# Gated complex-decay sequence mixing followed by top-2 mixture-of-experts feed-forward

A Trainium2 kernel in raw Bass, and a series of changes to it. Each change is traced through the code, then its result is given.

`dispatch` walks `NG` = 4 groups of `GT` = 8 token tiles: it normalises tokens, computes routing logits, picks two experts per token, scatters weighted rows to `rows_dram`, and mixes and gates the sequence into `gated`. `experts` then runs 72 row tiles through the expert weights in `ew` and adds the results to the residual. Most matmul operands are split into a high and a low float32r part, the high part by the Scalar engine and the low part by the Vector engine, or by Pool for the first two experts. Each engine runs its own program, and counting semaphores such as `u_lo_done`, `gated_done`, `xt_lo_done`, `w_lo_done` and `row_done` order the engines. PSUM banks, `ew_raw`, `xn` and `rows` are reused between groups, so many of the waits protect a reuse and not only a value.

## The inputs

The reference program's inputs, by name, type and shape:

~~~text
L0_attn_x: float32 [16, 256, 128]
L0_attn_W_re0: float32 [128, 64]
L0_attn_b_re0: float32 [64]
L0_attn_W_im0: float32 [128, 64]
L0_attn_b_im0: float32 [64]
L0_attn_W_re1: float32 [128, 64]
L0_attn_b_re1: float32 [64]
L0_attn_W_im1: float32 [128, 64]
L0_attn_b_im1: float32 [64]
L0_attn_W_gate: float32 [128, 128]
L0_attn_b_gate: float32 [128]
L0_ffn_Wg: float32 [128, 8]
L0_ffn_bg: float32 [8]
L0_ffn_W1: float32 [8, 128, 512]
L0_ffn_W2: float32 [8, 512, 128]
L0_ffn_W3: float32 [8, 128, 512]
~~~

## The kernel

This version passes the check below. Parts that the changes do not touch are left out, as marked.

~~~python
from contextlib import ExitStack
import numpy as np
import concourse.bass as bass
import concourse.mybir as mybir
F32 = mybir.dt.float32
F32R = mybir.dt.float32r
BF16 = mybir.dt.bfloat16
I32 = mybir.dt.int32
U32 = mybir.dt.uint32
ALU = mybir.AluOpType
ACT = mybir.ActivationFunctionType
X = mybir.AxisListType.X
P = 128
B, S, D = 16, 256, 128
TOK = B * S
NT = TOK // P
E, K, HID = 8, 2, 512
NC = HID // P
SC = 2
DP = D // SC
UW = 2 * SC * DP
GT = 8
NG = NT // GT
GB = GT // 2
HT4 = GT // 2
ROW = D + 1
REG = TOK + P
IDLE = E * REG
J = K * TOK // P + E
TURN = 8
TURNS = J // TURN
CT = 4
CHUNKS = NT // CT
PART = NT // (TURNS - 1)
EC = 3 * NC
EW = EC * P
DUMP = K * TOK
EPS = 1e-5
LOWEST = -3.0e38
R_VALS = np.linspace(0.999, 0.9, SC)
TH_VALS = np.linspace(0.01, 1.0, SC)
def mixing_tables():
    blocks = np.zeros((P, SC, 2, 2, P), np.float64)
    sums = np.zeros((2, SC, S), np.float64)
    lag = np.arange(P)[None, :] - np.arange(P)[:, None]
    for i in range(SC):
        a = complex(np.complex64(float(R_VALS[i]) * np.exp(1j * float(TH_VALS[i]))))
        powers = float(np.float32(1.0 - float(R_VALS[i]))) * np.exp(np.log(a) * np.arange(S))
        for part, f in enumerate((powers.real, -powers.imag)):
            blocks[:, i, part, 0] = np.where(lag >= 0, f[np.maximum(lag, 0)], 0.0)
            blocks[:, i, part, 1] = f[lag + P]
            sums[part, i] = np.cumsum(f)
    return blocks.reshape(P, -1).astype(np.float32), sums.reshape(2, -1).astype(np.float32)
def build(nc, x, w_re0, b_re0, w_im0, b_im0, w_re1, b_re1, w_im1, b_im1, w_gate, b_gate,
          w_g, b_g, w1, w2, w3, mix, mix_sums, out):
    rows_dram = nc.dram_tensor("rows_dram", (IDLE + P, ROW), F32).ap()
    y_dram = nc.dram_tensor("y_dram", (K * TOK, D), F32).ap()
    xn_dram = nc.dram_tensor("xn_dram", (TOK, D), F32).ap()
# ... lines 59 to 63 left out
    with ctx:
        def keep(name, shape, dt):
            return ctx.enter_context(nc.sbuf_tensor(name, shape, dt))
        def sem(name):
            return ctx.enter_context(nc.semaphore(name))
# ... lines 69 to 72 left out
        banks = [ctx.enter_context(nc.psum_tensor(f"bank{i}", [P, 512], F32)) for i in range(8)]
# ... lines 74 to 78 left out
def dispatch(nc, sem, banks, ident, ew, gated, plan, rows_dram, xn_tiles, x_tiles,
             w_proj, b_proj, w_gate, b_gate, w_g, b_g, w1, w2, w3, mix, mix_sums):
    ctx = ExitStack()
    with ctx:
        def sb(name, shape, dt):
            return ctx.enter_context(nc.sbuf_tensor(name, shape, dt))
        PW = UW + E
# ... lines 86 to 155 left out
        PAIRS = (2, 3, 0, 1)
# ... lines 157 to 175 left out
        gate_ready, tanh_done = sem("gate_ready"), sem("tanh_done")
        tanh_ready, gated_done = sem("tanh_ready"), sem("gated_done")
        route, wg_split = sem("route"), sem("wg_split")
        gap_done, exp_done, weight_done = sem("gap_done"), sem("exp_done"), sem("weight_done")
# ... lines 180 to 186 left out
        FIRST = 2
        N_CONSTS = 8
        block = ctx.enter_context(nc.Block())
        @block.sync
        def _(sp):
            def tokens(q):
                if q > 1:
                    sp.wait_ge(xn_done, (q - 1) * GT)
                sp.dma_start(x_in_sb[:, q % 2], x_tiles[:, q * GT:(q + 1) * GT, :]).then_inc(x_in[q % 2], 16)
            def weights(e):
                j = e % 2
                if e >= FIRST + 2:
                    sp.wait_ge(w_lo_done, e - 1 - FIRST)
                elif e >= 2:
                    sp.wait_ge(w_lo_first, e - 1)
                for m, w in enumerate((w1, w3)):
                    sp.dma_start(ew_raw[:, j, m * HID:(m + 1) * HID], w[e]).then_inc(w_in[j], 16)
                sp.dma_start(ew_raw[:, j, 2 * HID:EW].rearrange("p (c d) -> p c d", c=NC),
                             w2[e].rearrange("(c p) d -> p c d", p=P)).then_inc(w_in[j], 16)
# ... lines 206 to 228 left out
            starts = nc.values_load_multi_w_load_instructions(
                plan[0:1, 2 * J:2 * J + E], engines=[mybir.EngineType.SP], min_val=0, max_val=IDLE - P,
                skip_runtime_bounds_check_because="a count of rows is at most TOK")[1]
            for start in starts:
                sp.dma_start(rows_dram[bass.ds(start, P), :], pad_row[:]).then_inc(pad_out, 16)
# ... lines 234 to 237 left out
        def _(pool):
# ... lines 239 to 243 left out
            def inverse_deviation(q):
                pool.wait_ge(var_done, q + 1)
                if q:
                    pool.wait_ge(xn_done, q * GT)
                pool.tensor_tensor(rstd[:], var_eps[:], half_power[:], ALU.pow).then_inc(rstd_done, 1)
# ... lines 249 to 261 left out
            pool.memset(keep_sum[:, :, 0:1], 0.0).then_inc(made, 1)
            pool.iota(dest[:], [[TOK, K], [1, GT]], base=0, channel_multiplier=NT,
                      allow_small_or_imprecise_dtypes=True).then_inc(made, 1)
            pool.iota(steps[:], [[1, J]], base=0, channel_multiplier=0,
                      allow_small_or_imprecise_dtypes=True).then_inc(made, 1)
            for e in range(FIRST):
                pool.wait_ge(w_hi_done, e + 1)
                pool.tensor_tensor(ew[:, e * EC:(e + 1) * EC, 1], ew_raw[:, e % 2].rearrange("p (c d) -> p c d", c=EC),
                                   ew[:, e * EC:(e + 1) * EC, 0].bitcast(F32), ALU.subtract
                                   ).then_inc(w_lo_first, 1)
            inverse_deviation(1)
            for q in range(NG):
                k = q % 2
                pool.wait_ge(idx_done, q + 1)
                pool.wait_ge(dest_done, q + 1)
                for n in range(K * GT):
                    i, slot = n // K, n % K
                    pool.wait_ge(row_done, q * K * GT + n + 1)
                    at = slot * GT + i
                    pool.indirect_dma_start(
                        out=rows_dram[:, :],
                        out_offset=bass.IndirectOffsetOnAxis(ap=slot_row[:, k, at:at + 1], axis=0),
                        in_=rows[:, k, at, :], in_offset=None).then_inc(sent[k], 16)
                    if n == 2 and q:
                        pool.wait_ge(sent[1 - k], 16 * K * GT * ((q + 1) // 2))
                        pool.sem_inc(groups_sent, 1)
                    if n == K * GT - 6 and q + 2 < NG:
                        inverse_deviation(q + 2)
            for k in range(2):
                pool.wait_ge(sent[k], 16 * K * GT * (NG // 2))
        @block.scalar
        def _(act):
            for n, w in enumerate(w_proj):
                act.dma_start(proj_raw[:, n * DP:(n + 1) * DP], w).then_inc(proj_in, 16)
            act.dma_start(proj_raw[:, UW:PW], w_g).then_inc(proj_in, 16)
            act.preload_act_table(ACT.Exp)
            act.dma_start(mix_raw, mix).then_inc(mix_in, 16)
            act.wait_ge(proj_in, 16 * 5)
            act.activation(route_hi_lo[:, 0:E], proj_raw[:, UW:PW], ACT.Copy).then_inc(split_hi, 1)
            act.activation(proj_hi[:], proj_raw[:, 0:UW], ACT.Copy).then_inc(split_hi, 1)
            def weights_hi(e):
                act.wait_ge(w_in[e % 2], (e // 2 + 1) * 48)
                act.activation(ew[:, e * EC:(e + 1) * EC, 0], ew_raw[:, e % 2].rearrange("p (c d) -> p c d", c=EC),
                               ACT.Copy).then_inc(w_hi_done, 1)
            def gate_tanh(q):
                for half in range(2):
                    act.wait_ge(gate_ready, q * 2 + half + 1)
                    if q == 0:
                        act.wait_ge(split_lo, 4)
                    act.activation(tanh_t[:, 2 * q + half], gate_bank[half][:], ACT.Tanh, scale=0.5, bias=gbias[:]
                                   ).then_inc(tanh_done, 1)
            def tokens_hi(q):
                for half in range(2):
                    act.wait_ge(xt_ready, q * 2 + half + 1)
                    act.activation(xt_hi[:, half], xt_bank[half][:], ACT.Copy).then_inc(xt_hi_done, 1)
            def h_out(q, tb):
                act.wait_ge(h_ready, q * 2 + tb + 1)
                if q and tb == 0:
                    act.wait_ge(gated_done, q * 2)
                act.activation(h[:].rearrange("p (b t) d -> p t b d", t=2)[:, tb],
                               h_bank[tb][:].rearrange("p (b d) -> p b d", b=GB), ACT.Copy
                               ).then_inc(h_done, 1)
            def h_hi(q):
                for half in range(2):
                    act.wait_ge(ht_ready, q * 2 + half + 1)
                    act.activation(ht_hi[:, half], ht_bank[half][:], ACT.Copy).then_inc(ht_hi_done, 1)
            def projection_hi(q, first, end):
                for n in range(first, end):
                    act.wait_ge(u_ready, q * (GT // 2) + n + 1)
                    p = PAIRS[n]
                    act.activation(u_hi[:, 2 * p:2 * p + 2], u_bank[p][:].rearrange("p (i d) -> p i d", i=2),
                                   ACT.Copy).then_inc(u_hi_done, 1)
            def weighted_rows(q, first, end):
                for n in range(first, end):
                    i, slot = n // K, n % K
                    act.activation(rows[:, q % 2, slot * GT + i, 0:D], xn[:, q % 2, i], ACT.Copy,
                                   scale=weight[:, slot, i:i + 1]).then_inc(row_done, 1)
            def setup():
                act.wait_ge(consts_in, 16 * N_CONSTS)
                act.activation(gate_hi[:], gate_raw, ACT.Copy).then_inc(split_hi, 1)
                act.wait_ge(made, 1)
                act.activation(ident_r[:], ident[:], ACT.Copy).then_inc(split_hi, 1)
                act.wait_ge(mix_in, 16)
                act.activation(mix_hi[:], mix_raw, ACT.Copy).then_inc(mix_hi_done, 1)
                act.wait_ge(hb_ready, 1)
                act.activation(h_bias_hi[:].rearrange("p t d -> p (t d)"), h_bank[0][:, 0:2 * D], ACT.Copy
                               ).then_inc(hb_hi_done, 1)
            for q in range(NG):
                tokens_hi(q)
                if q == 0:
                    setup()
                else:
                    weighted_rows(q - 1, 6 if q > 1 else 4, K * GT)
                weights_hi(2 * q)
                weights_hi(2 * q + 1)
                if q:
                    h_out(q - 1, 0)
                else:
                    projection_hi(0, 0, 2)
                act.wait_ge(gap_done, q + 1)
                act.activation(ratio[:], gap[:], ACT.Exp).then_inc(exp_done, 1)
                if q:
                    h_out(q - 1, 1)
                    h_hi(q - 1)
                else:
                    projection_hi(0, 2, GT // 2)
                act.wait_ge(weight_done, q * 2 + 2)
                if q > 1:
                    act.wait_ge(groups_sent, q - 1)
                weighted_rows(q, 0, 4)
                if q:
                    projection_hi(q, 0, 2)
                    weighted_rows(q, 4, 6)
                    gate_tanh(q - 1)
                    projection_hi(q, 2, GT // 2)
            weighted_rows(NG - 1, 6, K * GT)
            for tb in range(2):
                h_out(NG - 1, tb)
# ... lines 380 to 382 left out
        def _(dve):
            def statistics(q, first, end):
                if first == 0:
                    dve.wait_ge(x_in[q % 2], q // 2 * 16 + 16)
                for i in range(first, end):
                    dve.bn_stats(stats[:, i], x_in_sb[:, q % 2, i]).then_inc(stats_done, 1)
            def next_statistics(q, i):
                if q + 1 < NG:
                    statistics(q + 1, i, i + 1)
            def deviation(q):
                dve.wait_ge(stats_done, q * GT + GT)
                dve.sem_inc(stats_seen, 1)
                for i in range(GT):
                    dve.bn_aggr(moments[:, i], stats[:, i]).then_inc(moments_done, 1)
            def variance(q):
                dve.wait_ge(moments_done, q * GT + GT)
                dve.tensor_scalar(var_eps[:], moments[:, :, 1], EPS, None, ALU.add).then_inc(var_done, 1)
            def projection_lo(q, n):
                dve.wait_ge(u_hi_done, q * (GT // 2) + n + 1)
                p = PAIRS[n]
                dve.tensor_tensor(u_lo[:, 2 * p:2 * p + 2], u_bank[p][:].rearrange("p (i d) -> p i d", i=2),
                                  u_hi[:, 2 * p:2 * p + 2].bitcast(F32), ALU.subtract).then_inc(u_lo_done, 1)
            def weights_lo(e):
                if e < FIRST:
                    return
                dve.wait_ge(w_hi_done, e + 1)
                dve.tensor_tensor(ew[:, e * EC:(e + 1) * EC, 1], ew_raw[:, e % 2].rearrange("p (c d) -> p c d", c=EC),
                                  ew[:, e * EC:(e + 1) * EC, 0].bitcast(F32), ALU.subtract
                                  ).then_inc(w_lo_done, 1)
            def h_lo(q, half):
                dve.wait_ge(ht_hi_done, q * 2 + half + 1)
                dve.tensor_tensor(ht_lo[:, half], ht_bank[half][:], ht_hi[:, half].bitcast(F32),
                                  ALU.subtract).then_inc(ht_lo_done, 1)
            def gated_half(q, half):
                dve.wait_ge(tanh_ready, q * 2 + half + 1)
                dve.scalar_tensor_tensor(
                    out=gated[:, q * GT + half * HT4:q * GT + (half + 1) * HT4, :].rearrange("p i d -> p (i d)"),
                    in0=gate_bank[half][:], scalar=1.0,
                    in1=h[:, half * HT4:(half + 1) * HT4].rearrange("p i d -> p (i d)"),
                    op0=ALU.add, op1=ALU.mult).then_inc(gated_done, 1)
            chained = [0]
            def chain(ins):
                ins.then_inc(route, 1)
                chained[0] += 1
            def chain_wait():
                dve.wait_ge(route, chained[0])
            statistics(0, 0, GT)
            deviation(0)
            variance(0)
            for q in range(NG):
                k = q % 2
                dve.wait_ge(rstd_done, q + 1)
                if q > 1:
                    dve.wait_ge(xn_out[k], q // 2 * 16)
                    dve.wait_ge(row_done, (q - 1) * K * GT)
                for i in range(GT):
                    dve.tensor_scalar(xn[:, k, i], x_in_sb[:, k, i], moments[:, i, 0:1], rstd[:, i:i + 1],
                                      ALU.subtract, ALU.mult).then_inc(xn_done, 1)
                if q == 0:
                    dve.wait_ge(split_hi, 2)
                    dve.tensor_tensor(route_hi_lo[:, E:2 * E], proj_raw[:, UW:PW],
                                      route_hi_lo[:, 0:E].bitcast(F32), ALU.subtract).then_inc(split_lo, 1)
                    dve.tensor_tensor(proj_lo[:], proj_raw[:, 0:UW], proj_hi[:].bitcast(F32), ALU.subtract
                                      ).then_inc(split_lo, 1)
                else:
                    projection_lo(q - 1, 2)
                    if q > 1:
                        gated_half(q - 2, 1)
                for half in range(2):
                    dve.wait_ge(xt_hi_done, q * 2 + half + 1)
                    dve.tensor_tensor(xt_lo[:, half], xt_bank[half][:], xt_hi[:, half].bitcast(F32),
                                      ALU.subtract).then_inc(xt_lo_done, 1)
                if q:
                    projection_lo(q - 1, 3)
                if q > 1:
                    gated_half(q - 2, 0)
                if q == 0:
                    dve.wait_ge(consts_in, 16 * N_CONSTS)
                    dve.tensor_scalar(gbias[:], gbias_raw, 0.5, None, ALU.mult).then_inc(split_lo, 1)
                    dve.wait_ge(split_hi, 3)
                    dve.tensor_tensor(gate_lo[:], gate_raw, gate_hi[:].bitcast(F32), ALU.subtract
                                      ).then_inc(split_lo, 1)
                    dve.wait_ge(mix_hi_done, 1)
                    dve.tensor_tensor(mix_lo[:], mix_raw, mix_hi[:].bitcast(F32), ALU.subtract
                                      ).then_inc(mix_lo_done, 1)
                    dve.wait_ge(hb_hi_done, 1)
                    dve.tensor_tensor(h_bias_lo[:].rearrange("p t d -> p (t d)"), h_bank[0][:, 0:2 * D],
                                      h_bias_hi[:].rearrange("p t d -> p (t d)").bitcast(F32), ALU.subtract
                                      ).then_inc(hb_lo_done, 1)
                    dve.wait_ge(made, 8)
                dve.wait_ge(logits_ready, q + 1)
                parts = logits_at.rearrange("p (i s e) -> p s i e", s=2, e=E)
                dve.tensor_tensor(logits[:], parts[:, 0], g_bias[:].unsqueeze(1).broadcast_to([P, GT, E]), ALU.add
                                  ).then_inc(logits_done, 1)
                if q + 1 < NG:
                    statistics(q + 1, 0, 1)
                dve.wait_ge(logits_done, q * 2 + 1)
                dve.tensor_tensor(logits[:], parts[:, 1], logits[:], ALU.add).then_inc(logits_done, 1)
                dve.wait_ge(logits_done, q * 2 + 2)
                for s, l in enumerate((logits, logits2)):
# ... lines 483 to 504 left out
                    if s == 0:
                        chain(dve.scalar_tensor_tensor(out=logits2[:], in0=chosen[:, 0], scalar=LOWEST,
                                                       in1=logits[:], op0=ALU.mult, op1=ALU.add))
                        weights_lo(2 * q)
                        chain_wait()
                if q + 1 < NG:
# ... lines 511 to 524 left out
                dve.wait_ge(weight_done, q * 2 + 1)
                dve.tensor_tensor(weight[:, 1], ratio[:], weight[:, 0], ALU.mult).then_inc(weight_done, 1)
                if q > 1:
                    dve.wait_ge(groups_sent, q - 1)
                chain(dve.tensor_copy(rows[:, k, :, D].bitcast(U32), dest[:]))
                dve.wait_ge(pos_ready, q + 1)
                chain(dve.tensor_tensor(position[:], pos_at.rearrange("p (e i) -> p e i", e=E),
                                        region[:].unsqueeze(2).broadcast_to([P, E, GT]), ALU.add))
                chain_wait()
                dve.tensor_scalar(dest[:], dest[:], float(GT), None, ALU.add).then_inc(dest_done, 1)
                chain(dve.tensor_tensor(picked[:], chosen[:],
                                        position[:].rearrange("p e i -> p i e").unsqueeze(1)
                                        .broadcast_to([P, K, GT, E]), ALU.mult))
                dve.tensor_copy(mask[:, :, 0], prefix[:, :, GT]).then_inc(counts_in, 1)
                chain_wait()
                with nc.allow_low_precision(reason="a whole number below 2^24, summed in float32"):
                    dve.tensor_reduce(slot_row[:, k], picked[:].rearrange("p s i e -> p (s i) e"), X, ALU.add
                                      ).then_inc(idx_done, 1)
                if q:
                    h_lo(q - 1, 0)
                    h_lo(q - 1, 1)
                projection_lo(q, 0)
                projection_lo(q, 1)
                if q + 1 < NG:
                    weights_lo(2 * q + 1)
                dve.wait_ge(counts_in, q + 1)
            for half in (1, 0):
                gated_half(NG - 2, half)
            for n in (2, 3):
                projection_lo(NG - 1, n)
            done = [0]
            def then(ins):
                ins.then_inc(planning, 1)
                done[0] += 1
                dve.wait_ge(planning, done[0])
            dve.wait_ge(count_ready, 1)
            then(dve.tensor_copy(count[:], pos_at[0:1, 0:E]))
            then(dve.tensor_scalar(padded[:], count[:], float(P - 1), None, ALU.add))
            then(dve.tensor_scalar(tiles_i[:], padded[:], 7, None, ALU.arith_shift_right))
            then(dve.tensor_copy(tiles_f[:], tiles_i[:]))
            then(dve.tensor_tensor_scan(tile_end[:], keep_sum[0:1, 0, 1:E + 1], tiles_f[:], 0.0,
                                        ALU.mult, ALU.add))
            then(dve.tensor_scalar(jump[:], tiles_f[:], float(-P), float(REG), ALU.mult, ALU.add))
            then(dve.tensor_tensor(passed, steps[:].unsqueeze(2).broadcast_to([1, J, E]),
                                   tile_end[:].unsqueeze(1).broadcast_to([1, J, E]), ALU.is_ge))
            then(dve.tensor_tensor(jumped, passed, jump[:].unsqueeze(1).broadcast_to([1, J, E]),
                                   ALU.mult))
            then(dve.tensor_reduce(plan_f[:, 0], jumped, X, ALU.add))
            then(dve.tensor_reduce(plan_f[:, 1], passed, X, ALU.add))
            then(dve.scalar_tensor_tensor(out=plan_g, in0=steps[:], scalar=float(P), in1=plan_f[:, 0],
                                          op0=ALU.mult, op1=ALU.add))
            dve.tensor_scalar(plan[:, 0:J], plan_g, float(IDLE), None, ALU.min).then_inc(planned, 1)
            dve.tensor_scalar(plan[:, J:2 * J], plan_f[:, 1], float(E - 1), float(2 * EW), ALU.min, ALU.mult
                              ).then_inc(planned, 1)
            dve.tensor_tensor(plan[:, 2 * J:], count[:], region[0:1, :], ALU.add).then_inc(planned, 1)
            weights_lo(E - 1)
            for half in range(2):
                h_lo(NG - 1, half)
            for half in range(2):
                gated_half(NG - 1, half)
        @block.tensor
        def _(pe):
            def product(to, lhs, rhs, first=True, last=True):
                (a_hi, a_lo), (b_hi, b_lo) = lhs, rhs
                pe.matmul(to, a_hi, b_hi, start=first, stop=False, skip_group_check=True)
                pe.matmul(to, a_hi, b_lo, start=False, stop=False, skip_group_check=True)
                return pe.matmul(to, a_lo, b_hi, start=False, stop=last, skip_group_check=True)
            def mixing(q, tb):
                if q:
                    pe.wait_ge(gated_done, q * 2)
                to = h_bank[tb][:].rearrange("p (b d) -> p b d", b=GB)
                for n, b in enumerate((h_bias_hi, h_bias_lo)):
                    pe.matmul(to, ident_r[:], b[:, tb].unsqueeze(1).broadcast_to([P, GB, D]),
                              start=(n == 0), stop=False, skip_group_check=True)
                pe.wait_ge(u_lo_done, (q + 1) * (GT // 2))
                halves = [(0, 1), (1, 0)] if tb else [(0, 0)]
                for i in range(SC):
                    to = h_bank[tb][:].rearrange("p (b s c) -> p b s c", b=GB, s=SC)[:, :, i]
                    terms = [(src, blk, part) for src, blk in halves for part in range(2)]
                    for n, (src, blk, part) in enumerate(terms):
                        at = ((i * 2 + part) * 2 + blk) * P
                        col = (i * 2 + part) * DP
                        u = [t[:].rearrange("p (b t) c -> p t b c", t=2)[:, src, :, col:col + DP]
                             for t in (u_hi, u_lo)]
                        mm = product(to, (mix_hi[:, at:at + P], mix_lo[:, at:at + P]), u,
                                     False, n == len(terms) - 1)
                mm.then_inc(h_ready, 1)
            def tokens_t(q):
                for half in range(2):
                    pe.wait_ge(xn_done, q * GT + (half + 1) * HT4)
                    for i in range(HT4):
                        t = pe.transpose(xt_bank[half][:, i * P:(i + 1) * P], xn[:, q % 2, half * HT4 + i], ident[:])
                    t.then_inc(xt_ready, 1)
            def h_t(q):
                pe.wait_ge(h_done, q * 2 + 2)
                for half in range(2):
                    for i in range(HT4):
                        t = pe.transpose(ht_bank[half][:, i * P:(i + 1) * P], h[:, half * HT4 + i], ident[:])
                    t.then_inc(ht_ready, 1)
            def gate(q):
                if q + 1 < NG:
                    pe.wait_ge(idx_done, q + 2)
                else:
                    pe.wait_ge(planning, 1)
                for half in range(2):
                    pe.wait_ge(ht_lo_done, q * 2 + half + 1)
                    product(gate_bank[half][:], (gate_hi[:], gate_lo[:]), (ht_hi[:, half], ht_lo[:, half])
                            ).then_inc(gate_ready, 1)
            def tanh_back(q):
                for half in range(2):
                    pe.wait_ge(tanh_done, q * 2 + half + 1)
                    for i in range(HT4):
                        t = pe.transpose(gate_bank[half][:, i * P:(i + 1) * P], tanh_t[:, 2 * q + half, i * P:(i + 1) * P],
                                         ident[:])
                    t.then_inc(tanh_ready, 1)
            def projection(q, first, end):
                for n in range(first, end):
                    p = PAIRS[n]
                    for i in (2 * p, 2 * p + 1):
                        half, at = i // HT4, (i % HT4) * P
                        mm = product(u_bank[p][:, (i % 2) * UW:(i % 2 + 1) * UW],
                                     (xt_hi[:, half, at:at + P], xt_lo[:, half, at:at + P]),
                                     (proj_hi[:], proj_lo[:]))
                    mm.then_inc(u_ready, 1)
            def bias_of_h():
                pe.wait_ge(consts_in, 16 * N_CONSTS)
                for tb in range(2):
                    for i in range(SC):
                        mm = pe.matmul(h_bank[0][:, tb * D + i * DP:tb * D + (i + 1) * DP],
                                       sums[:, i * S + tb * P:i * S + (tb + 1) * P],
                                       pbias[:, i * DP:(i + 1) * DP], start=True, stop=True)
                mm.then_inc(hb_ready, 1)
                pe.wait_ge(split_lo, 2)
            pe.wait_ge(made, 1)
            for q in range(NG):
                tokens_t(q)
                if q == 0:
                    bias_of_h()
                if q:
                    pe.wait_ge(idx_done, q)
                if q > 1:
                    pe.wait_ge(gated_done, (q - 1) * 2 - 1)
                for i in range(GT):
                    half, at = i // HT4, (i % HT4) * P
                    pe.wait_ge(xt_lo_done, q * 2 + half + 1)
                    to = logits_at[:, 2 * i * E:2 * (i + 1) * E]
                    pe.matmul(to, xt_hi[:, half, at:at + P], route_hi_lo[:], start=True, stop=False,
                              skip_group_check=True)
                    mm = pe.matmul(to[:, 0:E], xt_lo[:, half, at:at + P], route_hi_lo[:, 0:E], start=False,
                                   stop=True, skip_group_check=True)
                mm.then_inc(logits_ready, 1)
                if q:
                    mixing(q - 1, 0)
                    mixing(q - 1, 1)
                else:
                    projection(q, 0, GT // 2)
                pe.wait_ge(prefix_done, q + 1)
                to = pos_at.rearrange("p (e i) -> p e i", e=E)
                pe.matmul(to, before[:], mask[:, :, 1:GT + 1], start=True, stop=False)
                pe.matmul(to, ones_bf[:], prefix[:, :, 0:GT], start=False, stop=True).then_inc(pos_ready, 1)
                if q:
                    h_t(q - 1)
                    projection(q, 0, 2)
                    gate(q - 1)
                    projection(q, 2, GT // 2)
# ... lines 690 to 695 left out
            pe.wait_ge(counts_in, NG)
            pe.wait_ge(gated_done, (NG - 1) * 2)
            pe.wait_ge(idx_done, NG)
            pe.matmul(pos_at[:, 0:E], ones_bf[:], mask[:, :, 0], start=True, stop=True).then_inc(count_ready, 1)
# ... lines 700 to 704 left out
def experts(nc, sem, banks, ident, ew, gated, plan, rows_dram, y_dram, x_tiles, xn_tiles,
            y_tiles, out_tiles):
    ctx = ExitStack()
    with ctx:
        def sb(name, shape, dt):
            return ctx.enter_context(nc.sbuf_tensor(name, shape, dt))
        row = sb("row", [P, TURN, ROW], F32)
        xt_hi = sb("row_t_hi", [P, 2, P], F32R)
        xt_lo = sb("row_t_lo", [P, 2, P], F32R)
# ... lines 714 to 716 left out
        ht_lo = sb("hid_t_lo", [P, 2, HID], F32R)
        y = sb("y", [P, TURN, D], F32)
        x_all = sb("x_all", [P, NT, D], F32)
        xn_all = sb("xn_all", [P, NT, D], F32)
        pair = sb("pair", [P, K, NT, D], F32)
        a_bank, c_bank, ht_bank = banks[0:2], banks[2:4], banks[4:6]
        xt_bank, y_bank = banks[6], banks[7]
        row_in = [sem(f"row_in{k}") for k in range(TURN)]
        y_out = [sem(f"y_out{k}") for k in range(TURN)]
        xt_ready, xt_hi_done, xt_lo_done = sem("e_xt_ready"), sem("e_xt_hi_done"), sem("e_xt_lo_done")
        a_ready, silu_done = sem("a_ready"), sem("silu_done")
# ... lines 728 to 735 left out
        def tiles(eng, turn, head=1):
            for g in range(head):
                turn(g)
            with eng.Fori(head, TURNS - 1) as g:
                turn(g)
            turn(TURNS - 1)
        def chunk_of(t, c):
            return t[:, c * CT:(c + 1) * CT, :].rearrange("p i d -> p (i d)")
        def has(j, back):
            return not isinstance(j, int) or 0 <= j - back < J
        def loaded(eng, first, count, most):
            return nc.values_load_multi_w_load_instructions(
                plan[0:1, bass.ds(first, count)], engines=[eng], min_val=0, max_val=most,
                skip_runtime_bounds_check_because="the plan is clamped to this range on the chip")[1]
        def load_pair(eng, c):
            eng.dma_start(pair[:, :, c * CT:(c + 1) * CT, :], y_tiles[:, :, c * CT:(c + 1) * CT, :]
                          ).then_inc(pair_in[c], 16)
        @block.sync
        def _(sp):
            def turn(g):
                starts = loaded(mybir.EngineType.SP, g * TURN, TURN, IDLE)
                for k in range(TURN):
                    if not isinstance(g, int) or g:
                        sp.wait_ge(y_out[k], g * 16)
                    sp.dma_start(row[:, k], rows_dram[bass.ds(starts[k], P), :]).then_inc(row_in[k], 16)
                    if k == TURN // 2 and (not isinstance(g, int) or g):
                        part = bass.ds(g * PART - PART, PART)
                        sp.dma_start(x_all[:, part, :], x_tiles[:, part, :]).then_inc(tail_in, 16)
                        sp.dma_start(xn_all[:, part, :], xn_tiles[:, part, :]).then_inc(tail_in, 16)
            tiles(sp, turn)
            for k in range(TURN):
                sp.wait_ge(y_out[k], 16 * TURNS)
            for c in range(0, CHUNKS, 2):
                load_pair(sp, c)
# ... lines 770 to 775 left out
        def _(pool):
            with pool.Fori(0, TURNS) as g:
                for k in range(TURN):
                    pool.wait_ge(y_done, g * TURN + k + 1)
                    pool.sem_inc(y_seen, 1)
                    pool.indirect_dma_start(
# ... lines 782 to 784 left out
                        bounds_check=DUMP - 1, oob_is_err=False).then_inc(y_out[k], 16)
            pool.wait_ge(tail_in, 32 * (TURNS - 1))
            for c in range(CHUNKS):
                pool.wait_ge(pair_in[c], 16)
# ... lines 789 to 791 left out
        def _(act):
# ... lines 793 to 795 left out
            def row_hi(j):
                act.wait_ge(xt_ready, j + 2)
                b = (k_of[0] + 1) % 2
                act.activation(xt_hi[:, b], xt_bank[:, 0:P], ACT.Copy).then_inc(xt_hi_done, 1)
            def hidden_hi(j):
                act.wait_ge(ht_ready, j + 2)
                b = (k_of[0] - 1) % 2
                act.activation(ht_hi[:, b], ht_bank[b][:], ACT.Copy).then_inc(ht_hi_done, 1)
            k_of = [-1]
            def turn(g):
                for k in range(TURN):
                    j = g * TURN + k
                    k_of[0] = k
                    if has(j, -1):
# ... lines 810 to 815 left out
            tiles(act, turn)
            k_of[0] = TURN
            hidden_hi(J)
            for k in range(TURN):
                act.wait_ge(y_out[k], 16 * TURNS)
            for c in range(1, CHUNKS, 2):
                load_pair(act, c)
# ... lines 823 to 826 left out
        def _(dve):
# ... lines 828 to 831 left out
            def row_lo(j, b):
                dve.wait_ge(xt_hi_done, j + 2)
                dve.tensor_tensor(xt_lo[:, b], xt_bank[:, 0:P], xt_hi[:, b].bitcast(F32), ALU.subtract
                                  ).then_inc(xt_lo_done, 1)
            def hidden_lo(j, b):
                dve.wait_ge(ht_hi_done, j + 2)
                dve.tensor_tensor(ht_lo[:, b], ht_bank[b][:], ht_hi[:, b].bitcast(F32), ALU.subtract
                                  ).then_inc(ht_lo_done, 1)
            def result(j, g, k):
                dve.wait_ge(y_ready, j + 2)
                if not isinstance(g, int) or g:
                    dve.wait_ge(y_out[k], g * 16)
                dve.tensor_reduce(y[:, k], y_bank[:, 0:2 * D].rearrange("p (a d) -> p d a", a=2), X, ALU.add
                                  ).then_inc(y_done, 1)
            def turn(g):
                for k in range(TURN):
                    j = g * TURN + k
                    if has(j, -1):
                        row_lo(j, (k + 1) % 2)
# ... lines 851 to 854 left out
                    if has(j, 2):
                        result(j, g if k >= 2 else g - 1, (k - 2) % TURN)
                    if has(j, 1):
                        hidden_lo(j, (k - 1) % 2)
            row_lo(-1, 0)
            tiles(dve, turn, head=2)
            result(J, TURNS - 1, TURN - 2)
            hidden_lo(J, (J - 1) % 2)
            result(J + 1, TURNS - 1, TURN - 1)
            def total(c):
                dve.wait_ge(part_sum_done, c + 1)
                dve.tensor_tensor(chunk_of(pair[:, 0], c), chunk_of(pair[:, 0], c), chunk_of(pair[:, 1], c), ALU.add
                                  ).then_inc(sum_done, 1)
            def finish(c):
                dve.wait_ge(silu2_done, c + 1)
                dve.scalar_tensor_tensor(out=chunk_of(pair[:, 0], c), in0=chunk_of(pair[:, 1], c), scalar=0.5,
                                         in1=chunk_of(gated, c), op0=ALU.mult, op1=ALU.mult).then_inc(prod_done, 1)
                dve.wait_ge(prod_done, c + 1)
                dve.tensor_tensor(chunk_of(pair[:, 0], c), chunk_of(pair[:, 0], c), chunk_of(x_all, c), ALU.add
                                  ).then_inc(res_done, 1)
# ... lines 875 to 880 left out
        def _(pe):
            pe.sem_inc(hid_done, 1)
            pe.sem_inc(ht_lo_done, 2)
            def transpose_row(g, k):
                pe.wait_ge(row_in[k], g * 16 + 16)
                pe.transpose(xt_bank[:, 0:P], row[:, k, 0:D], ident[:]).then_inc(xt_ready, 1)
            def chunk(col, c, part, n=1):
                at = bass.ds(col + (2 * c + part) * P, (2 * n - 1) * P) if n > 1 else None
                if n > 1:
                    w = flat[:, bass.ds(col + 2 * c * P + part * P, 2 * n * P)] if part == 0 else \
                        flat[:, bass.ds(col + 2 * c * P, 2 * n * P)]
                    return w.rearrange("p (c s d) -> p c s d", s=2, d=P)[:, :, part]
                return flat[:, bass.ds(col + 2 * c * P, 2 * P)]
            flat = ew[:].rearrange("p c s d -> p (c s d)")
            def up(b, col):
                for c, bank, ready in ((0, a_bank[b], a_ready), (NC, c_bank[b], c_ready)):
                    hi, lo = (chunk(col, c, part, NC) for part in range(2))
                    to = bank[:].rearrange("p (c d) -> p c d", c=NC)
                    pe.matmul(to, xt_hi[:, b], hi, start=True, stop=False)
                    pe.matmul(to, xt_lo[:, b], hi, start=False, stop=False)
                    pe.matmul(to, xt_hi[:, b], lo, start=False, stop=True).then_inc(ready, 1)
            def transpose_hidden(j, b):
                pe.wait_ge(hid_done, j + 1)
                for c in range(NC):
                    t = pe.transpose(ht_bank[b][:, c * P:(c + 1) * P], hid[:, b, c * P:(c + 1) * P], ident[:])
                t.then_inc(ht_ready, 1)
            def down(j, b, col):
                pe.wait_ge(ht_lo_done, j + 1)
                for c in range(NC):
                    w = chunk(col, 2 * NC + c, 0)
                    hi, lo = ht_hi[:, b, c * P:(c + 1) * P], ht_lo[:, b, c * P:(c + 1) * P]
                    pe.matmul(y_bank[:, 0:2 * D], hi, w, start=(c == 0), stop=False, skip_group_check=True)
                    mm = pe.matmul(y_bank[:, 0:D], lo, w[:, 0:D], start=False, stop=(c == NC - 1),
                                   skip_group_check=True)
                mm.then_inc(y_ready, 1)
            def turn(g):
                lead = 2 if not isinstance(g, int) or g else 0
                columns = loaded(mybir.EngineType.PE, g * TURN + (J - lead), TURN + lead, (E - 1) * 2 * EW)
                for k in range(TURN):
                    j = g * TURN + k
                    pe.wait_ge(xt_lo_done, j + 1)
                    if has(j, -1):
                        transpose_row(g if k < TURN - 1 else g + 1, (k + 1) % TURN)
                    up(k % 2, columns[k + lead])
                    if has(j, 1):
# ... lines 926 to 930 left out
            turn(0)
            with pe.Fori(1, TURNS - 1) as g:
                turn(g)
            columns = turn(TURNS - 1)
            transpose_hidden(J, (J - 1) % 2)
            down(J, (J - 2) % 2, columns[TURN])
            down(J + 1, (J - 1) % 2, columns[TURN + 1])
_INS = ["L0_attn_x", "L0_attn_W_re0", "L0_attn_b_re0", "L0_attn_W_im0", "L0_attn_b_im0", "L0_attn_W_re1",
        "L0_attn_b_re1", "L0_attn_W_im1", "L0_attn_b_im1", "L0_attn_W_gate", "L0_attn_b_gate", "L0_ffn_Wg",
        "L0_ffn_bg", "L0_ffn_W1", "L0_ffn_W2", "L0_ffn_W3"]
def kernel(**inputs):
# ... lines 942 to 947 left out
    args = [nc.dram_tensor(name, a.shape, mybir.dt.from_np(a.dtype), kind="ExternalInput").ap()
            for name, a in arrays.items()]
    args.append(nc.dram_tensor("out", (B, S, D), F32, kind="ExternalOutput").ap())
# ... lines 951 to 954 left out
~~~

## The check

Each version is built for the chip and then run in the instruction-level simulator with its race detector on. The run must end, and the outputs must be finite and agree with the reference within bounds. A version can fail by a data race (a PSUM bank conflict among them), a semaphore race, a deadlock, NaN or inf, wrong values, a read of memory that it has not written, or a refusal by the build. The simulator fills memory that was never written with NaN and refuses most reads of bytes that still belong to an earlier tile.

## Change 1, to the kernel above

~~~diff
--- before.py
+++ after.py
@@ -452,10 +452,6 @@
                     dve.wait_ge(xt_hi_done, q * 2 + half + 1)
                     dve.tensor_tensor(xt_lo[:, half], xt_bank[half][:], xt_hi[:, half].bitcast(F32),
                                       ALU.subtract).then_inc(xt_lo_done, 1)
-                if q:
-                    projection_lo(q - 1, 3)
-                if q > 1:
-                    gated_half(q - 2, 0)
                 if q == 0:
                     dve.wait_ge(consts_in, 16 * N_CONSTS)
                     dve.tensor_scalar(gbias[:], gbias_raw, 0.5, None, ALU.mult).then_inc(split_lo, 1)
@@ -548,7 +544,7 @@
                 if q + 1 < NG:
                     weights_lo(2 * q + 1)
                 dve.wait_ge(counts_in, q + 1)
-            for half in (1, 0):
+            for half in range(2):
                 gated_half(NG - 2, half)
             for n in (2, 3):
                 projection_lo(NG - 1, n)
~~~

The change removes `projection_lo(q - 1, 3)` and `gated_half(q - 2, 0)` from the Vector loop and runs the final `gated_half(NG - 2, half)` calls in ascending order. Two things are to be checked: whether `u_lo_done` reaches the `(q + 1) * (GT // 2)` that `mixing` waits for in every group, and whether `gated_done` reaches each awaited count with both halves of every group written to `gated`.

Each `projection_lo` call adds one to `u_lo_done`. Group 0 gets `projection_lo(q, 0)` and `projection_lo(q, 1)` in iteration 0 and `projection_lo(q - 1, 2)` in iteration 1, which makes 3. The next call on the Vector queue is `projection_lo(1, 0)`, and it stands behind `dve.wait_ge(pos_ready, q + 1)`, a wait for 2 in iteration 1.

On the Tensor engine, iteration 1 calls `mixing(q - 1, 0)`, which waits for `u_lo_done` at `(q + 1) * (GT // 2)` = 4. The matmul that raises `pos_ready` to 2 comes after both `mixing` calls on that queue. So the Tensor engine waits for 4 with the count at 3, the missing increment stands behind a wait for `pos_ready` 2 with that count at 1, and the matmul that would raise it stands behind the Tensor engine's wait.

`gated_done` has a second fault. Iterations 2 and 3 issue only `gated_half(q - 2, 1)`, so half 0 of groups 0 and 1 is never written to `gated`, and `mixing(1, 0)` in iteration 2 would want 2 against 1. Iteration 1 stops before that is reached.

Verdict: it deadlocks.

Result: the version deadlocked.

~~~text
DeadlockException: Deadlock detected!
simulate(): machine quiescent with 54 timeline(s) still parked — deadlock:
  core 0 I-1238: parked on DeviceAcquire { device: Engine { engine: PE, component: WAIT_STAGE }, role: OTHER, parts: DeviceParts { mask: 65535, mode: 0 } }
  core 0 I-1238: parked on SemWait { wait: SyncWait { sync_type: semaphore, id: 134, ant_name: Some("u_lo_done"), wait_mode: sem_ge_imm, wait_value: Some(4), wait_reg: None }, receive_overhead_ns: 29 }
  core 0 I-1239: parked on DeviceAcquire { device: Engine { engine: PE, component: WAIT_STAGE }, role: OTHER, parts: DeviceParts { mask: 65535, mode: 0 } }
  core 0 I-1240: parked on DeviceAcquire { device: Engine { engine: PE, component: WAIT_STAGE }, role: OTHER, parts: DeviceParts { mask: 65535, mode: 0 } }
[cut]
~~~

## Change 2, to the kernel above

~~~diff
--- before.py
+++ after.py
@@ -445,17 +445,15 @@
                     dve.tensor_tensor(proj_lo[:], proj_raw[:, 0:UW], proj_hi[:].bitcast(F32), ALU.subtract
                                       ).then_inc(split_lo, 1)
                 else:
+                    if q > 1:
+                        gated_half(q - 2, 0)
+                        gated_half(q - 2, 1)
                     projection_lo(q - 1, 2)
-                    if q > 1:
-                        gated_half(q - 2, 1)
+                    projection_lo(q - 1, 3)
                 for half in range(2):
                     dve.wait_ge(xt_hi_done, q * 2 + half + 1)
                     dve.tensor_tensor(xt_lo[:, half], xt_bank[half][:], xt_hi[:, half].bitcast(F32),
                                       ALU.subtract).then_inc(xt_lo_done, 1)
-                if q:
-                    projection_lo(q - 1, 3)
-                if q > 1:
-                    gated_half(q - 2, 0)
                 if q == 0:
                     dve.wait_ge(consts_in, 16 * N_CONSTS)
                     dve.tensor_scalar(gbias[:], gbias_raw, 0.5, None, ALU.mult).then_inc(split_lo, 1)
@@ -548,7 +546,7 @@
                 if q + 1 < NG:
                     weights_lo(2 * q + 1)
                 dve.wait_ge(counts_in, q + 1)
-            for half in (1, 0):
+            for half in range(2):
                 gated_half(NG - 2, half)
             for n in (2, 3):
                 projection_lo(NG - 1, n)
@@ -590,8 +588,6 @@
                 pe.matmul(to, a_hi, b_lo, start=False, stop=False, skip_group_check=True)
                 return pe.matmul(to, a_lo, b_hi, start=False, stop=last, skip_group_check=True)
             def mixing(q, tb):
-                if q:
-                    pe.wait_ge(gated_done, q * 2)
                 to = h_bank[tb][:].rearrange("p (b d) -> p b d", b=GB)
                 for n, b in enumerate((h_bias_hi, h_bias_lo)):
                     pe.matmul(to, ident_r[:], b[:, tb].unsqueeze(1).broadcast_to([P, GB, D]),
@@ -663,7 +659,7 @@
                 if q:
                     pe.wait_ge(idx_done, q)
                 if q > 1:
-                    pe.wait_ge(gated_done, (q - 1) * 2 - 1)
+                    pe.wait_ge(gated_done, (q - 1) * 2)
                 for i in range(GT):
                     half, at = i // HT4, (i % HT4) * P
                     pe.wait_ge(xt_lo_done, q * 2 + half + 1)
~~~

The change issues both `gated_half(q - 2, ...)` calls and both late `projection_lo` calls before the `xt_lo` split, and replaces `mixing`'s `gated_done` wait by a higher count before the logits. Two things are to be checked: whether that single wait orders every `h_bank` write in `mixing` after the `gated_half` reads, and whether the moved calls' `tanh_ready` and `u_hi_done` waits can be met before `xt_lo_done` advances.

The removed wait in `mixing(q - 1, tb)` asked for `(q - 1) * 2`: 2 in iteration 2 and 4 in iteration 3, and nothing for `mixing(0, tb)`. The wait before the logits now asks for the same counts, and both `mixing` calls follow it on the Tensor queue. The Trainium skill's PSUM page says that matmuls start in program order, so the bias matmuls and the products into `h_bank` come after both `gated_half` reads. After the loop stands `pe.wait_ge(gated_done, (NG - 1) * 2)` with 6.

Ahead of the `xt_lo` split the kernel above already had `gated_half(q - 2, 1)`, whose `tanh_ready` count, `(q - 1) * 2`, covers both halves. Half 0 needs one less, so no new Tensor work is awaited there. `projection_lo(q - 1, 3)` needs `u_hi_done` at `q * 4`. The Scalar engine issues `projection_hi` for group `q - 1` up to `GT // 2` in iteration `q - 1`, ahead of `tokens_hi(q)`, which supplies `xt_hi_done`. The split waited for that later work anyway, so the moved waits close no circle.

Verdict: it passes the check.

Result: the version passed the check.

## Change 3, on top of change 2

~~~diff
--- before.py
+++ after.py
@@ -659,7 +659,7 @@
                 if q:
                     pe.wait_ge(idx_done, q)
                 if q > 1:
-                    pe.wait_ge(gated_done, (q - 1) * 2)
+                    pe.wait_ge(gated_done, (q - 1) * 2 - 1)
                 for i in range(GT):
                     half, at = i // HT4, (i % HT4) * P
                     pe.wait_ge(xt_lo_done, q * 2 + half + 1)
~~~

The change lowers the `gated_done` count that the Tensor engine awaits before the logits matmuls from `(q - 1) * 2` to one less. Two things are to be checked: whether the `logits_at` matmuls remain ordered after the `gated_half` reads of any bank they share, and whether `mixing`, which has no `gated_done` wait, writes `h_bank` only after both halves of `gated_half` have finished with `gate_bank` and `h`.

In iterations 2 and 3 the Tensor engine now awaits `gated_done` at 1 and 3, which leaves `gated_half(q - 2, 1)` unproved. The first logits matmul also stands behind `pe.wait_ge(xt_lo_done, q * 2 + half + 1)`, that is 5 and 7 with `half` at 0. That increment belongs to the `xt_lo` subtraction, which the Vector engine issues after `gated_half(q - 2, 0)`, `gated_half(q - 2, 1)` and two `projection_lo` calls. The Trainium skill's PSUM page calls the Vector queue a strict FIFO, so half 1's read is over when the count arrives, whatever bank `logits_at` lies in.

`mixing(q - 1, 0)` and `mixing(q - 1, 1)` follow these matmuls on the Tensor queue, so the bias matmuls into `h_bank` inherit that order. The products further wait for `u_lo_done` at `q * 4`, whose last increment is `projection_lo(q - 1, 3)`, issued behind both halves. The buffer `h` is written by `h_out`, which keeps `act.wait_ge(gated_done, q * 2)`. After the loop the wait for `(NG - 1) * 2` = 6 is still there. A lower count opens no overlap.

Verdict: it passes the check.

Result: the version passed the check.

## Change 4, on top of change 2

~~~diff
--- before.py
+++ after.py
@@ -592,6 +592,8 @@
                 for n, b in enumerate((h_bias_hi, h_bias_lo)):
                     pe.matmul(to, ident_r[:], b[:, tb].unsqueeze(1).broadcast_to([P, GB, D]),
                               start=(n == 0), stop=False, skip_group_check=True)
+                if q:
+                    pe.wait_ge(gated_done, q * 2)
                 pe.wait_ge(u_lo_done, (q + 1) * (GT // 2))
                 halves = [(0, 1), (1, 0)] if tb else [(0, 0)]
                 for i in range(SC):
~~~

The change adds a wait for `gated_done` at `q * 2` inside `mixing`, between the bias matmuls and the wait on `u_lo_done`. Two things are to be checked: whether the bias matmuls into `h_bank`, issued ahead of this wait, are ordered after the `gated_half` reads by an earlier wait, and whether `gated_done` can reach `q * 2` at every call without work queued behind `mixing`.

In iterations 2 and 3 the Tensor engine passes `pe.wait_ge(gated_done, (q - 1) * 2)`, for 2 and 4, ahead of the logits. The calls `mixing(q - 1, 0)` and `mixing(q - 1, 1)` come after it on the same queue, where the Trainium skill's PSUM page has matmuls start in program order. The bias matmuls into `h_bank` therefore follow both `gated_half` reads of group `q - 2`, although the added wait stands behind them. `mixing(0, tb)` skips the added wait, and no `gated_half` has been issued by then. After the loop stands `pe.wait_ge(gated_done, (NG - 1) * 2)`, for 6.

Inside `mixing(q, tb)` the added count is `q * 2`, and the very next wait is `u_lo_done` at `(q + 1) * (GT // 2)`. The last increment of the latter is `projection_lo(q, 3)`. For groups 1 and 2 the Vector engine issues it after both `gated_half` calls of group `q - 1`; for group 3 it comes after the closing `gated_half(NG - 2, half)` calls, which bring `gated_done` to 6. Any state that meets the `u_lo_done` wait has met the added one, so the new wait needs nothing that was not needed already.

Verdict: it passes the check.

Result: the version passed the check.

## Change 5, on top of change 2

~~~diff
--- before.py
+++ after.py
@@ -26,9 +26,10 @@
 ROW = D + 1
 REG = TOK + P
 IDLE = E * REG
-J = K * TOK // P + E
+J = K * TOK // P + E - 1
 TURN = 8
-TURNS = J // TURN
+TURNS = -(-J // TURN)
+LAST = J - (TURNS - 1) * TURN
 CT = 4
 CHUNKS = NT // CT
 PART = NT // (TURNS - 1)
@@ -285,7 +286,7 @@
                     if n == 2 and q:
                         pool.wait_ge(sent[1 - k], 16 * K * GT * ((q + 1) // 2))
                         pool.sem_inc(groups_sent, 1)
-                    if n == K * GT - 6 and q + 2 < NG:
+                    if n == K * GT - 3 and q + 2 < NG:
                         inverse_deviation(q + 2)
             for k in range(2):
                 pool.wait_ge(sent[k], 16 * K * GT * (NG // 2))
@@ -351,7 +352,7 @@
                 if q == 0:
                     setup()
                 else:
-                    weighted_rows(q - 1, 6 if q > 1 else 4, K * GT)
+                    weighted_rows(q - 1, 4 if q > 1 else 12, K * GT)
                 weights_hi(2 * q)
                 weights_hi(2 * q + 1)
                 if q:
~~~

The change lowers `J` by one, rounds `TURNS` up, defines `LAST`, issues `inverse_deviation(q + 2)` later, and alters where the resumed `weighted_rows` starts. Two things are to be checked: whether `weighted_rows` writes each row of `rows` once per group, with `row_done` matching the scatter's waits, and whether the `experts` loops of `TURNS` by `TURN` read only valid `plan` entries and keep all semaphore counts matched.

For group 0 the Scalar engine issues `weighted_rows(q, 0, 4)` in iteration 0, and the `weighted_rows(q, 4, 6)` call is under `if q:`. In iteration 1 the resumed call has `q > 1` false and starts at 12. Rows 0 to 3 and 12 to 15 are written, and 4 to 11 are not.

Pool counts increments and not rows. At `n` = 4 it waits for `row_done` 5, and the write of row 12 supplies that fifth increment. It then scatters `at` = 2, that is `rows[:, 0, 2, :]`. The Vector engine has written only column `D` there, through `rows[:, k, :, D]`; columns 0 to 127 hold nothing. For groups 1 and 2 rows 4 and 5 are written twice.

The `experts` loops are also wrong. With `J` = 71 and 9 * 8 = 72 steps of work, `has(j, -1)` is false at 70 and 71, so `xt_lo_done` ends at 1 + 70 = 71 while the Tensor engine awaits 72, and the last `loaded` call reads entries 133 to 142 where the columns end at 141. The scatter of group 0 comes before all of that and reads unwritten bytes of `rows`.

Verdict: it reads memory that it has not written, or goes out of bounds.

Result: the version read memory that it had not written, or went out of bounds.

~~~text
RuntimeError: Attempt to read data for sbuf tensor rows (id: 43) accessed memory that's partially uninitialized
~~~
